# A change to a kernel

A Trainium2 kernel in raw Bass. Each change is traced through the code before it is run; then its result is given, and at the end why.

## The inputs

From the reference program:

~~~python
kernel_name = 'mk_gps_d1_gnn_r8_305a37'
~~~

The reference program's inputs, by name, type and shape:

~~~text
x: float32 [12500, 256]
src: int32 [200000]
dst: int32 [200000]
L0_gnn_weight: float32 [256, 256]
L0_gnn_attn_l: float32 [4, 64]
L0_gnn_attn_r: float32 [4, 64]
L0_mix_Wq: float32 [256, 256]
L0_mix_Wk: float32 [256, 256]
L0_mix_Wv: float32 [256, 256]
L0_mix_Wm: float32 [256, 256]
L0_mix_W1: float32 [512, 512]
L0_mix_W2: float32 [512, 256]
L0_mix_g1: float32 [256]
L0_mix_b1: float32 [256]
L0_mix_g2: float32 [256]
L0_mix_b2: float32 [256]
L0_ffn_sW1: float32 [256, 256]
L0_ffn_sb1: float32 [256]
L0_ffn_sW2: float32 [256, 128]
L0_ffn_sb2: float32 [128]
L0_ffn_sW3: float32 [128, 256]
L0_ffn_sb3: float32 [256]
L0_ffn_eW1: float32 [4, 256, 128]
L0_ffn_eb1: float32 [4, 128]
L0_ffn_eW2: float32 [4, 128, 64]
L0_ffn_eb2: float32 [4, 64]
L0_ffn_eW3: float32 [4, 64, 256]
L0_ffn_eb3: float32 [4, 256]
L0_ffn_gW: float32 [256, 4]
L0_ffn_gb: float32 [4]
~~~

## The kernel

This version passes the check below. Parts that the changes do not touch are left out, as marked.

~~~python
from contextlib import ExitStack
import concourse.bass as bass
from concourse import mybir
F32 = mybir.dt.float32
F32R = mybir.dt.float32r
I32 = mybir.dt.int32
ALU = mybir.AluOpType
ACT = mybir.ActivationFunctionType
AXX = mybir.AxisListType.X
N_NODES = 12500
C = 256
HEADS, HEAD_CH = 4, 64
MIX_HEADS, MIX_CH = 8, 32
EXPERTS, TOPK = 4, 2
LN_EPS, ATT_EPS = 1e-5, 1e-6
P = 128
R = 125
T = 4
GR = R * T
NG = N_NODES // GR
CK = C // P
BANK = 512
XT_W = C + HEADS
XA_W = XT_W + HEADS
KX_W = C + 2
KD_STEP = P + 16
W_AT, W_TOTAL = {}, 0
for _name, _chunks, _cols in (("Wq", 2, 256), ("W1", 4, 512), ("W2", 4, 256), ("sW1", 2, 256), ("sW2", 2, 128),
                              ("sW3", 1, 256), ("eW1", 8, 128), ("eW2", 4, 128), ("eW3", 2, 256)):
    W_AT[_name] = (W_TOTAL, _cols)
    W_TOTAL += _chunks * _cols
SEMAPHORES = (
# ... lines 33 to 44 stand in the diff
    ctx = ExitStack()
    with ctx:
        def sb(name, shape, dt=F32, stack=ctx):
            return stack.enter_context(nc.sbuf_tensor(name, shape, dt))
        S = {name: ctx.enter_context(nc.semaphore("s_" + name)) for name in SEMAPHORES}
        def due(count):
            return not isinstance(count, int) or count > 0
        table_xt = nc.dram_tensor("table_xt", [N_NODES, XT_W], F32)
# ... lines 53 to 58 stand in the diff
            return t[:].rearrange("p j n -> p (j n)")
        src_rows = A["src"][0:N_NODES].rearrange("(g p j) -> g p j", p=R, j=T)
# ... lines 61 to 70 left out
        b2_bc = sb("b2_bc", [R, C])
# ... lines 72 to 75 left out
        e2_bias = sb("e2_bias", [P, 2])
        beats = sb("beats", [R, EXPERTS, 2, EXPERTS])
# ... lines 78 to 84 stand in the diff
        rs = [sb(f"rs_{n}", [R, T]) for n in "xmyzv"]
        nm = [sb(f"nm_{n}", [R, T]) for n in "xmyzv"]
# ... lines 87 to 92 stand in the diff
        attn_bc = sb("attn_bc", [P, 2, C], stack=ctx0)
# ... lines 94 to 101 stand in the diff
        w_raw = sb("w_raw", [P, W_TOTAL], stack=ctx1)
        wk_hi = sb("wk_hi", [P, CK, C], F32R, stack=ctx1)
# ... lines 104 to 106 left out
        x1T_hi = [sb(f"x1T_hi{n}", [P, CK, GR], F32R, stack=ctx1) for n in range(2)]
        x1T_lo = [sb(f"x1T_lo{n}", [P, CK, GR], F32R, stack=ctx1) for n in range(2)]
# ... lines 109 to 117 left out
        xn1 = [sb(f"xn1_{n}", [R, T, C], stack=ctx1) for n in range(2)]
        xr_hi = [sb(f"xr_hi{n}", [R, T, KX_W], F32R, stack=ctx1) for n in range(2)]
# ... lines 120 to 123 left out
        xts = [sb(f"xts{n}", [R, T, XT_W], stack=ctx1) for n in range(2)]
# ... lines 125 to 130 left out
        base = sb("base", [R, T, C])
        xmid = [sb(f"xmid{n}", [R, T, C]) for n in range(2)]
        scaleT = sb("scaleT", [P, GR], F32R)
        mT_hi = sb("mT_hi", [P, CK, GR], F32R)
        mT_lo = sb("mT_lo", [P, CK, GR], F32R)
        pad = sb("pad", [P, P])
        kden = sb("kden", [P, CK, T * KD_STEP])
        den_sel = sb("den_sel", [P, CK, T, P], F32R)
# ... lines 139 to 141 left out
        z_hi = sb("z_hi", [P, CK, GR], F32R)
        z_lo = sb("z_lo", [P, CK, GR], F32R)
        s1_hi = sb("s1_hi", [P, 2, GR], F32R)
        s1_lo = sb("s1_lo", [P, 2, GR], F32R)
        e1_hi = sb("e1_hi", [P, 4, GR], F32R)
        e1_lo = sb("e1_lo", [P, 4, GR], F32R)
        s2_hi = sb("s2_hi", [P, GR], F32R)
        s2_lo = sb("s2_lo", [P, GR], F32R)
        relu = [sb(f"relu{n}", [P, 2, GR]) for n in range(3)]
        gb_bc = sb("gb_bc", [R, EXPERTS])
        logitsT = sb("logitsT", [P, GR])
# ... lines 153 to 158 left out
        rank = sb("rank", [R, T, EXPERTS])
        top_e = sb("top_e", [R, T, EXPERTS])
# ... lines 161 to 166 stand in the diff
        def rowt(b, j):
            return psum[0:R, b + j // 2, (j % 2) * C:(j % 2 + 1) * C]
# ... lines 169 to 174 left out
        def split_mm(pe, out, w, x, first, last):
            (wh, wl), (xh, xl) = w, x
            pe.matmul(out, wh, xh, start=first, stop=False)
            pe.matmul(out, wh, xl, start=False, stop=False)
# ... lines 179 to 187 left out
        def dma16(v, par):
            return 16 * (v // 2 + 1) if isinstance(v, int) else 8 * (v - par) + 16
        def load_idx(sp, v, par):
            sp.dma_start(idx[par][:, 0, :], src_rows[v]).then_inc(S[f"idx{par}"], 16)
            sp.dma_start(idx[par][:, 1, :], dst_rows[v]).then_inc(S[f"idx{par}"], 16)
# ... lines 193 to 204 left out
        def enter_phase2(eng):
            eng.wait_ge(S["p1_pe"], 1)
            eng.wait_ge(S["p1_act"], 1)
            eng.wait_ge(S["p1_dve"], 1)
            eng.wait_ge(S["p1_pool"], 1)
            eng.wait_ge(S["tables"], 1)
        @block.sync
# ... lines 212 to 217 stand in the diff
            sp.dma_start(attn_bc[:, 0, :], A["L0_gnn_attn_r"].rearrange("h d -> (h d)").partition_broadcast(P)).then_inc(
                S["w_first"], 16)
            sp.dma_start(attn_bc[:, 1, :], A["L0_gnn_attn_l"].rearrange("h d -> (h d)").partition_broadcast(P)).then_inc(
                S["w_first"], 16)
            load_x(1, 1, "x")
            sp.wait_ge(S["xn1"], T)
            load_x(2, 0, "x")
            sp.wait_ge(S["zeroed"], 1)
            def load(to, of):
                sp.dma_start(to, of, allow_slow_non_contiguous=True).then_inc(S["w_later"], 16)
            load(wr("Wq", 2), rows_of("L0_mix_Wq"))
# ... lines 229 to 245 left out
            load(b2_bc[:], A["L0_mix_b2"].partition_broadcast(R))
# ... lines 247 to 251 left out
            def phase1(v, par):
                if not isinstance(v, int) or v + 3 < NG:
                    sp.wait_ge(S["xn1"], T * (v + 2))
                    load_x(v + 3, 1 - par, "x")
                elif v + 2 <= NG:
# ... lines 257 to 274 stand in the diff
                if c:
                    if due(i - 1):
                        sp.wait_ge(S["out"], i - 1)
                    sp.dma_start(out_rows[i - 2], flat(xmid[par])).then_inc(S[f"st{par}"], 16)
# ... lines 279 to 289 stand in the diff
        def _(pe):
            def transposes(src, b, done, norm=None, before=0):
                for j in range(T):
                    if norm is not None:
                        pe.wait_ge(S[norm], before + j + 1)
                    for c in range(CK):
                        last = pe.transpose(psum[:, b + c, j * R:(j + 1) * R], src[:, j, c * P:(c + 1) * P],
                                            ident[0:R, 0:R])
                last.then_inc(S[done], 1)
            def tile(t, c, j):
                return t[:, c, j * R:(j + 1) * R]
            def p1_transpose(v, par):
                if due(v):
                    pe.wait_ge(S["x1T"], v)
                transposes(xn1[par], 0, "x1t", "xn1", T * v)
            def p1_k(v, par):
                pe.wait_ge(S["x1T"], v + 1)
# ... lines 307 to 313 left out
            def p1_table(v, par, pair):
                if due(2 * v + pair):
                    pe.wait_ge(S["xts"], 2 * v + pair)
# ... lines 317 to 321 left out
                last.then_inc(S["xt_mm"], 1)
            def p1_kx(v, par, pair, first=False, last=False):
                if pair == 0:
                    pe.wait_ge(S["k_split"], v + 1)
                    pe.wait_ge(S["x_split"], v + 1)
                for j in (2 * pair, 2 * pair + 1):
                    for q in range(CK):
                        end = split_mm(pe, psum[:, 6 + q, 0:KX_W],
                                       (k_hi[par][:, j, q * P:(q + 1) * P], k_lo[par][:, j, q * P:(q + 1) * P]),
                                       (xr_hi[par][:, j, :], xr_lo[par][:, j, :]),
# ... lines 332 to 334 left out
            def phase1(v, par, kx=True, more=True):
                p1_k(v, par)
                if more:
                    p1_transpose(v + 1, 1 - par)
                for pair in range(2):
                    p1_table(v, par, pair)
                    if kx:
                        p1_kx(v - 1, 1 - par, pair, first=isinstance(v, int) and v == 1)
            def hidden(name, chunk, o, b, x, n=CK):
                for c in range(n):
                    last = split_mm(pe, colT(b), (wslice(w_hi, name, chunk + c, o * P, P),
# ... lines 346 to 357 stand in the diff
                for j in range(T):
                    for q in range(CK):
# ... lines 360 to 364 left out
            pe.wait_ge(S["w_split1"], 1)
# ... lines 366 to 368 left out
            phase1(NG - 1, (NG - 1) % 2, more=False)
# ... lines 370 to 372 left out
                    last = pe.matmul(psum[:, 0, o:o + 1], wslice(w_raw, "W1", 2 + c, o * P, P), b1_col[:, c:c + 1],
                                     start=c == 0, stop=c == CK - 1)
# ... lines 375 to 381 stand in the diff
                for q in range(CK):
                    last = pe.transpose(psum[:, 4 + c, q * P:(q + 1) * P], kx[:, q, c * P:(c + 1) * P], ident[:])
            last.then_inc(S["kxt_mm"], 1)
            pe.wait_ge(S["kxT"], 1)
            for q in range(CK):
                for c in range(CK):
                    last = pe.matmul(psum[:, 1, q * P:(q + 1) * P], wv[:, c, q * P:(q + 1) * P],
# ... lines 389 to 395 stand in the diff
            last.then_inc(S["p1_pe"], 1)
            def w1_part(half, o, b, x):
                for c in range(CK):
                    k = 2 * half + c
                    last = split_mm(pe, colT(b), (wslice(w_hi, "W1", k, o * P, P), wslice(w_lo, "W1", k, o * P, P)),
                                    (x[0][:, c, :], x[1][:, c, :]), k == 0, k == 3)
                return last
            def w2_pair(i, pair, c):
# ... lines 404 to 406 left out
                if c:
                    if pair == 1:
                        pe.wait_ge(S["e1_relu"], 4 * (i - 2) + 1)
                    elif due(2 * (i - 1)):
                        pe.wait_ge(S["s1_relu"], 2 * (i - 1))
                for j in (2 * pair, 2 * pair + 1):
                    for k in range(4):
                        last = split_mm(pe, rowt(0, j), (tile(h_hi, k, j), tile(h_lo, k, j)),
# ... lines 415 to 421 stand in the diff
                    for j in range(T):
                        last = pe.transpose(psum[:, 5, j * R:(j + 1) * R], scale_rows[:, j, :], ident[0:R, 0:R])
                    last.then_inc(S["scale_t"], 1)
                def logits_of_z():
                    for c in range(CK):
                        pe.matmul(colT(1), gate_w[:, c, 0, :], z_hi[:, c, :], start=c == 0, stop=False)
                        last = pe.matmul(colT(1), gate_w[:, c, 1, :], z_lo[:, c, :], start=False, stop=c == CK - 1)
                    return last
                def hidden_of_xn():
                    w1_part(0, 0, 4, xT)
                    w1_part(0, 1, 5, xT)
                if b:
# ... lines 434 to 441 stand in the diff
                        w1_part(1, o, 4 + o, mT).then_inc(S["h_mm"], 1)
                if c:
                    if not b:
                        if due(i - 1):
                            pe.wait_ge(S["y"], i - 1)
                    transposes(row_z, 0, "zt", "z_norm", T * (i - 2))
# ... lines 448 to 457 stand in the diff
                    if b:
                        if due(4 * (i - 1) + 2):
# ... lines 460 to 463 left out
                    hidden("sW1", 0, 0, 5, zT).then_inc(S["s1_mm"], 1)
                    logits_of_z().then_inc(S["lg_mm"], 1)
                    hidden("sW1", 0, 1, 0, zT).then_inc(S["s1_mm"], 1)
                if a and not started:
# ... lines 468 to 478 stand in the diff
                            pe.wait_ge(S["s1_relu"], 2 * (i - 2) + 1)
                            for j in range(T):
# ... lines 481 to 483 left out
                        hidden("eW1", 2 * e, 0, 1 + e, zT).then_inc(S["e1_mm"], 1)
# ... lines 485 to 498 left out
                if c:
# ... lines 500 to 503 left out
                    hidden("sW2", 0, 0, 4, (s1_hi, s1_lo)).then_inc(S["s2_mm"], 1)
# ... lines 505 to 521 left out
                if a:
# ... lines 523 to 527 left out
                    pe.wait_ge(S["qz"], i + 1)
                    for j in range(T):
# ... lines 530 to 532 left out
                        if j % 2:
                            last.then_inc(S["m_mm"], 1)
# ... lines 535 to 538 left out
                if c:
# ... lines 540 to 554 left out
                    last.then_inc(S["out_mm"], 1)
# ... lines 556 to 562 left out
            phase2(NG + 1, (NG + 1) % 2, a=False, b=False)
        @block.scalar
        def _(act):
            def normalize(out, src, which, done):
                for j in range(T):
                    act.activation(out[:, j, :], src(j), ACT.Identity, bias=nm[which][:, j:j + 1],
                                   scale=rs[which][:, j:j + 1]).then_inc(S[done], 1)
            def p1_norm(v, par):
                act.wait_ge(S["rs_x1"], v + 1)
                if due(v - 1):
                    act.wait_ge(S["x1t"], v - 1)
                if due(v - 1):
                    act.wait_ge(S["x_split"], v - 1)
                normalize(xn1[par], lambda j: xb[par][:, j, :], LX[par], "xn1")
            def p1_copyT(v, par):
# ... lines 578 to 583 stand in the diff
                if due(v - 1):
                    act.wait_ge(S["k_split"], v - 1)
                act.activation(kf[par][:], rows4(2), ACT.Exp).then_inc(S["k_exp"], 1)
                if more >= 1:
                    p1_copyT(v + 1, 1 - par)
                for pair in range(2):
                    act.wait_ge(S["xt_mm"], 2 * v + pair + 1)
                    if pair == 0:
                        if due(2 * dma16(v - 2, par)):
                            act.wait_ge(S[f"tab{par}"], 2 * dma16(v - 2, par))
                    act.activation(als[par][:, 2 * pair:2 * pair + 2, :], psum[0:R, 4:6, XT_W:XA_W], ACT.Copy)
                    act.activation(xts[par][:, 2 * pair:2 * pair + 2, :], psum[0:R, 4:6, 0:XT_W],
                                   ACT.Copy).then_inc(S["xts"], 1)
                if more >= 2:
# ... lines 598 to 605 left out
            for v in range(NG - 3, NG):
                phase1(v, v % 2, more=NG - 1 - v)
# ... lines 608 to 612 left out
                if v == NG - 1:
                    for c in range(CK):
                        act.activation(wslice(w_hi, "W1", 2 + c), wslice(w_raw, "W1", 2 + c), ACT.Identity,
# ... lines 616 to 632 stand in the diff
            act.wait_ge(S["p1_pe"], 1)
            act.activation(g_hi[:], psum[:, 5, :].rearrange("p (q n) -> p q n", q=CK),
                           ACT.Copy).then_inc(S["g_hi"], 1)
            act.drain().then_inc(S["p1_act"], 1)
            def relu_split(out, hi, b, bias, count, mm, done):
                if due(count):
                    act.wait_ge(S[mm], count)
                act.activation(out, colT(b), ACT.Relu, bias=bias)
                act.activation(hi, colT(b), ACT.Relu, bias=bias).then_inc(S[done], 1)
            def copy_scales(i):
                if due(i - 1):
                    act.wait_ge(S["scale_t"], i - 1)
                act.activation(scaleT[:], colT(5), ACT.Copy).then_inc(S["scaleT"], 1)
            def soft_exp(i, a, c):
                act.wait_ge(S["soft_sub"], i + 1)
                part = slice(0 if c else 1, 2 if a else 1)
                act.activation(soft_e[:, part, :, :], soft[:, part, :, :], ACT.Exp).then_inc(S["soft_exp"], 1)
            def phase2(i, par, a=True, b=True, c=True, started=False):
                if b:
# ... lines 652 to 662 stand in the diff
                    if due(i - 2):
                        act.wait_ge(S["zt"], i - 2)
                    normalize(row_z, lambda j: xmid[par][:, j, :], LZ, "z_norm")
# ... lines 666 to 668 left out
                for o in range(2):
# ... lines 670 to 672 left out
                    if c and o == 0:
                        if due(i - 1):
                            act.wait_ge(S["zt"], i - 1)
                        act.activation(z_hi[:], colT(0, 2), ACT.Copy).then_inc(S["z_hi"], 1)
                if b:
                    if due(2 * (i - 2)):
                        act.wait_ge(S["e1_lo"], 2 * (i - 2))
# ... lines 680 to 689 stand in the diff
                    for o in range(2):
                        relu_split(relu[2][:, o, :], s1_hi[:, o, :], 5 if o == 0 else 0, s1_bias[:, o:o + 1],
                                   2 * (i - 2) + o + 1, "s1_mm", "s1_relu")
                        if o == 0:
                            act.wait_ge(S["lg_mm"], i - 1)
                            act.activation(logitsT[:], colT(1), ACT.Copy).then_inc(S["lg"], 1)
# ... lines 696 to 716 left out
                if a:
                    for q in range(CK):
                        act.wait_ge(S["q_den"], 2 * i + q + 1)
                        act.activation(z_hi[:, q, :], qf[:, q, :], ACT.Copy).then_inc(S["qz_hi"], 1)
                if c:
# ... lines 722 to 726 left out
                    for q in range(2):
                        if due(2 * (i - 2) + q + 1):
                            act.wait_ge(S["e2_mm"], 2 * (i - 2) + q + 1)
                        act.activation(relu[0][:, q, :], colT(2 + q), ACT.Relu,
# ... lines 731 to 733 left out
                    for q in range(2):
                        if due(2 * (i - 2) + q + 1):
                            act.wait_ge(S["e2g"], 2 * (i - 2) + q + 1)
# ... lines 737 to 743 stand in the diff
            enter_phase2(act)
            phase2(0, 0, b=False, c=False, started=True)
            phase2(1, 1, c=False)
            phase2(2, 0)
            steps(act, phase2, 3, NG)
            phase2(NG, NG % 2, a=False)
            phase2(NG + 1, (NG + 1) % 2, a=False, b=False)
        @block.vector
        def _(dve):
            tt, ts, stt = dve.tensor_tensor, dve.tensor_scalar, dve.scalar_tensor_tensor
            def stats(which, tiles, src):
                for j in tiles:
                    dve.bn_stats(bn[which % 4][:, j, :], src(j))
            def aggregate(which, done):
                dve.drain()
                for j in range(T):
                    last = dve.bn_aggr(mv[which][:, j, :], bn[which % 4][:, j, :])
                last.then_inc(S[done], 1)
            def p1_stats(v, par):
                dve.drain()
                if due(dma16(v, par)):
                    dve.wait_ge(S[f"x{par}"], dma16(v, par))
                if due(v - 1):
                    dve.wait_ge(S["rs_x1"], v - 1)
# ... lines 768 to 783 left out
            tt(wx_lo[:], wx_raw[:], wx_hi[:], ALU.subtract).then_inc(S["w_split1"], 1)
            def p1_lowT(v, par):
                dve.wait_ge(S["x1T_hi"], v + 1)
                tt(x1T_lo[par][:], colT(0, 2), x1T_hi[par][:], ALU.subtract).then_inc(S["x1T"], 1)
            def phase1(v, par, more=2):
                if due(v - 1):
                    dve.wait_ge(S["kx"], v - 1)
                dve.wait_ge(S["xn1"], T * (v + 1))
                if isinstance(v, int) and v < 2:
                    dve.wait_ge(S["xr_ones"], 1)
                dve.tensor_copy(xr_hi[par][:, :, 0:C], xn1[par][:]).then_inc(S["xr_hi"], 1)
# ... lines 795 to 799 left out
                stt(kf[par][:], rows4(2), 1.0, kf[par][:], ALU.add, ALU.max).then_inc(S["kf"], 1)
# ... lines 801 to 810 left out
            def small_constants():
# ... lines 812 to 820 left out
                dve.wait_ge(S["zeroed"], 1)
# ... lines 822 to 824 left out
                for n, at in ((0, EXPERTS), (1, 0)):
                    tt(gate_w[:, :, n, at:at + EXPERTS], gw_raw[:], gate_w[:, :, 0, 0:EXPERTS], ALU.subtract)
# ... lines 827 to 831 left out
                ts(w2_nmean[:], w2_nmean[:], -1.0 / C, None, ALU.mult).then_inc(S["w2_mean"], 1)
                tt(out_bias[64:64 + EXPERTS + 1, :], ob_raw[64:64 + EXPERTS + 1, :], ob_hi[64:64 + EXPERTS + 1, :],
                   ALU.subtract)
            def second_parts(n):
                dve.wait_ge(S["w_hi"], n + 1)
                lo, hi = plain_parts[n]
                tt(w_lo[:, lo:hi], w_raw[:, lo:hi], w_hi[:, lo:hi], ALU.subtract).then_inc(S["w_lo"], 1)
                if n == 1:
# ... lines 840 to 855 stand in the diff
                    dve.wait_ge(S["qz_hi"], 2 * i)
                ts(qf[:], colT(6, 2), 0.0, None, ALU.min).then_inc(S["q_min"], 1)
# ... lines 858 to 866 stand in the diff
                else:
# ... lines 868 to 871 left out
            dve.memset(kden[:], 0.0)
# ... lines 873 to 879 stand in the diff
            per = MIX_HEADS // CK
            for q in range(CK):
                for d in (0, 64):
                    at = kden[:, q, :].rearrange("p (j n) -> p j n", j=T)[:, :, d + q * per:d + (q + 1) * per]
                    ts(at, head_mask[:, 0:P:MIX_CH].unsqueeze(1).broadcast_to([P, T, per]), kx[:, q, C:C + 1], None,
                       ALU.mult)
            dve.wait_ge(S["kv_mm"], 1)
            for q in range(CK):
                last = tt(kvT[:, q, :], psum[:, 1, q * P:(q + 1) * P], head_mask[:], ALU.mult)
            last.then_inc(S["kvT"], 1)
            p2_feature(0)
            for q in range(CK):
                for j in range(T):
                    rows = [d + 16 * j + q * per for d in (0, 64)]
                    tt(den_sel[:, q, j, :].rearrange("p (h n) -> p h n", h=per),
                       ident[:, rows[0]:rows[0] + per].unsqueeze(2).broadcast_to([P, per, MIX_CH]),
                       ident[:, rows[1]:rows[1] + per].unsqueeze(2).broadcast_to([P, per, MIX_CH]), ALU.add)
            dve.wait_ge(S["g_hi"], 1)
            tt(g_lo[:], psum[:, 5, :].rearrange("p (q n) -> p q n", q=CK), g_hi[:],
               ALU.subtract).then_inc(S["g_split"], 1)
            dve.drain().then_inc(S["p1_dve"], 1)
            def soft_chain_in(i, par, a, c):
                if a:
                    dve.wait_ge(S[f"gath{par}"], 8 * dma16(i, par))
                    tt(soft[:, 1, :, :], ag[par][:], xg[par][:, :, C:C + HEADS], ALU.add)
# ... lines 905 to 918 left out
                tt(s, s, m.unsqueeze(3).broadcast_to(s.shape), ALU.subtract).then_inc(S["soft_sub"], 1)
# ... lines 920 to 944 left out
            def top_weights(i):
# ... lines 946 to 962 left out
                tt(scale_rows[:, :, 32:32 + EXPERTS], top_e[:], top_hi[:], ALU.subtract).then_inc(S["gate_rows"], 1)
            def one_over_den(i):
                dve.wait_ge(S["den"], i + 1)
                rden = psum[:, 6, P:P + R]
                ts(rden, psum[:, 6, 0:R], ATT_EPS, None, ALU.add)
# ... lines 968 to 972 left out
                tt(rdenT[64:P, 0:R], psum[64:P, 6, P:P + R], rdenT[64:P, 0:R], ALU.subtract).then_inc(S["den_rows"], 1)
            def y_stats_end(i):
                if due(2 * i):
                    dve.wait_ge(S["w2"], 2 * i)
# ... lines 977 to 984 stand in the diff
                dve.drain()
                if due(v):
                    dve.wait_ge(S["base"], v)
                for h in range(HEADS):
                    for j in range(T):
# ... lines 990 to 996 stand in the diff
                        last.then_inc(S["gnn"], 1)
                    dve.drain()
            def phase2(i, par, a=True, b=True, c=True, more=True, started=False):
                if b:
                    residual(i - 1, 1 - par, (0,))
                    if due(i):
                        dve.wait_ge(S["mT_hi"], i)
                    tt(mT_lo[:], colT(0, 2), mT_hi[:], ALU.subtract).then_inc(S["mT"], 1)
                    graph_layer(i - 1, 1 - par)
                if c:
                    if due(i - 1):
                        dve.wait_ge(S["z_hi"], i - 1)
# ... lines 1009 to 1016 stand in the diff
                    soft_chain_in(i, par, a, c)
# ... lines 1018 to 1024 left out
                if b:
                    if due(2 * i - 1):
                        dve.wait_ge(S["w2"], 2 * i - 1)
                    if due(i - 1):
                        dve.wait_ge(S["rs_y"], i - 1)
                    stats(LY, (0, 1), lambda j: rowt(0, j))
                if b and not c:
                    y_stats_end(i)
                if a:
                    for q in range(CK):
                        dve.wait_ge(S["dx"], 2 * i + q + 1)
                        rows = qf[:, q, :].rearrange("p (j n) -> p j n", j=T)
                        tt(rows, rows, psum[:, 6 + q, :].rearrange("p (j n) -> p j n", j=T)[:, :, 0:R],
                           ALU.mult).then_inc(S["q_den"], 1)
                    for q in range(CK):
                        dve.wait_ge(S["qz_hi"], 2 * i + q + 1)
                        last = tt(z_lo[:, q, :], qf[:, q, :], z_hi[:, q, :], ALU.subtract)
# ... lines 1042 to 1049 stand in the diff
                    if due(i - 1):
                        dve.wait_ge(S["gb"], i - 1)
                    for q in range(2):
                        tt(relu[0][:, q, :], relu[0][:, q, :], colT(4 + q), ALU.mult).then_inc(S["e2g"], 1)
                if a:
                    if due(i):
                        dve.wait_ge(S["rs_m"], i)
                    for pair in range(2):
                        dve.wait_ge(S["m_mm"], 2 * i + pair + 1)
                        stats(LM, (2 * pair, 2 * pair + 1), lambda j: rowt(6, j))
                    aggregate(LM, "mv_m")
# ... lines 1061 to 1066 left out
                if b:
                    if due(i):
                        dve.wait_ge(S["rs_y"], i)
                    if due(dma16(i - 3, 1 - par)):
                        dve.wait_ge(S[f"st{1 - par}"], dma16(i - 3, 1 - par))
# ... lines 1072 to 1076 left out
                    if due(i):
                        dve.wait_ge(S["base"], i)
                    tt(xmid[1 - par][:], xmid[1 - par][:], base[:], ALU.add).then_inc(S["xmid"], 1)
# ... lines 1080 to 1088 left out
                if c:
                    if due(i - 1):
                        dve.wait_ge(S["out_mm"], i - 1)
                    tt(xmid[par][:], xmid[par][:], rows4(2), ALU.add).then_inc(S["out"], 1)
            enter_phase2(dve)
            dve.wait_ge(S["masks"], 1)
# ... lines 1095 to 1098 left out
            phase2(2, 0)
            steps(dve, phase2, 3, NG - 1)
            phase2(NG - 1, (NG - 1) % 2, more=False)
            phase2(NG, NG % 2, a=False)
            phase2(NG + 1, (NG + 1) % 2, a=False, b=False)
        @block.gpsimd
        def _(pool):
            ptt, pts = pool.tensor_tensor, pool.tensor_scalar
            def rstd(which, mvs, count, done, plus_one=None):
                if due(count):
                    pool.wait_ge(S[mvs], count)
                ptt(veps[which][:], mv[which][:, :, 1], eps[:], ALU.add)
                pts(nmean[which][:], mv[which][:, :, 0], -1.0, None, ALU.mult)
                pool.drain()
# ... lines 1113 to 1119 stand in the diff
            pool.memset(eps[:], LN_EPS)
# ... lines 1121 to 1127 stand in the diff
            for n in range(2):
                pool.memset(xr_hi[n][:, :, C:C + 1].bitcast(F32), 1.0)
                pool.memset(xr_hi[n][:, :, C + 1:C + 2].bitcast(F32), 0.0)
                last = pool.memset(xr_lo[n][:, :, C:C + 2].bitcast(F32), 0.0)
            last.then_inc(S["xr_ones"], 1)
# ... lines 1133 to 1139 stand in the diff
                    pool.wait_ge(S["kx"], v - 1)
                ptt(xr_lo[par][:, :, 0:C], xn1[par][:], xr_hi[par][:, :, 0:C], ALU.subtract).then_inc(S["x_split"], 1)
                if more:
                    p1_rstd(v + 2, par)
                pool.wait_ge(S["k_hi"], v + 1)
                ptt(k_lo[par][:], kf[par][:], k_hi[par][:], ALU.subtract).then_inc(S["k_split"], 1)
# ... lines 1146 to 1152 left out
            for n, sign in ((0, 1), (1, -1)):
                last = pool.affine_select(out=beats[:, :, n, :], in_=beats[:, :, n, :], compare_op=ALU.is_gt, fill=0.0,
                                          base=0, pattern=[[sign, EXPERTS], [-sign, EXPERTS]], channel_multiplier=0)
# ... lines 1156 to 1171 stand in the diff
                for j in tiles:
                    pool.indirect_dma_start(xg[par][:, j, :], None, table_xt.ap(), bass.IndirectOffsetOnAxis(
# ... lines 1174 to 1176 left out
            def low(out, src, hi, done):
                ptt(out, src, hi, ALU.subtract).then_inc(S[done], 1)
            def phase2(i, par, a=True, b=True, c=True, more=True):
                ahead = a and more and b
                if a:
                    if not isinstance(i, int) or i > 1:
                        gathers(par, (2, 3))
                    else:
                        pool.wait_ge(S[f"idx{par}"], 2 * dma16(i, par))
# ... lines 1186 to 1195 left out
                if b:
                    if due(i):
                        pool.wait_ge(S["t"], i)
                    if due(i):
                        pool.wait_ge(S["gnn"], i)
                    if ahead:
                        pool.wait_ge(S[f"idx{1 - par}"], 2 * dma16(i + 1, 1 - par))
                    bv = base[:].rearrange("p j (h d) -> p j h d", h=HEADS)
                    ptt(bv, bv, gnn[:].unsqueeze(2).broadcast_to([R, T, HEADS, HEAD_CH]),
                        ALU.add).then_inc(S["base"], 1)
# ... lines 1206 to 1215 left out
                    low(s2_lo[:], relu[2][:, 0, :], s2_hi[:], "s2_lo")
                if b:
# ... lines 1218 to 1225 stand in the diff
                    rstd(LM, "mv_m", i + 1, "rs_m")
                if b:
                    if due(T * (i - 1)):
                        pool.wait_ge(S["z_norm"], T * (i - 1))
                    rstd(LZ, "mv_z", i, "rs_z")
            enter_phase2(pool)
            phase2(0, 0, b=False, c=False)
            phase2(1, 1, c=False)
            phase2(2, 0)
            steps(pool, phase2, 3, NG - 1)
            phase2(NG - 1, (NG - 1) % 2, more=False)
            phase2(NG, NG % 2, a=False)
            phase2(NG + 1, (NG + 1) % 2, a=False, b=False)
# ... lines 1239 to 1256 left out
~~~

## The check

Each version is built for the chip and then run in the instruction-level simulator with its race detector on. The run must end, and the outputs must be finite and agree with the reference within bounds. A version can fail by a data race, a semaphore race, a deadlock, NaN or inf, wrong values, a read of memory that it has not written, or a refusal by the build. The simulator fills memory that was never written with NaN and refuses most reads of bytes that still belong to an earlier tile. The race detector takes semaphore waits and drains, with what follows from them, as order. Queue order serves between TensorE's matmuls and transposes, except in the row-tile case below; on another engine it does not order a compute instruction's write after an earlier compute instruction's read, whatever the distance. It also counts as data races, when nothing orders them, two engines on one PSUM bank and 32-partition quadrant, reads included; two matmuls from different row tiles of one tiling mode into one bank and quadrant; and two Pool instructions in which different Q7 cores both read or both write the same 16 partitions, the cores being counted from each operand's start partition. A wait on an engine's compute instruction covers its earlier compute instructions. Most reads of SBUF or PSUM bytes last written under another tensor's name are refused, padding included.

## Change 1, to the kernel above

~~~diff
--- before.py
+++ after.py
@@ -33,12 +33,12 @@
     "base", "den", "den_rows", "dx", "e1_lo", "e1_mm", "e1_relu", "e2_hi", "e2_lo", "e2_mm", "e2_relu", "e2g",
     "g_hi", "g_split", "gate_rows", "gates", "gath0", "gath1", "gb", "gnn", "gw", "h_lo", "h_mm", "h_relu", "hb_mm", "ident", "lg", "lg_mm", "lt_mm",
     "idx0", "idx1", "k_exp", "k_hi", "k_mm", "k_split", "kf", "kvT", "kv_mm", "kx", "kxT", "kxs", "kxt_mm", "mT",
-    "mT_hi", "m_mm", "m_norm", "masks", "mt", "mv_m", "mv_x", "mv_x1", "mv_y", "mv_z", "out", "out_mm", "p1_act",
-    "p1_dve", "p1_pe", "p1_pool", "q", "q_den", "q_exp", "q_min", "q_mm", "qz", "qz_hi", "rs_m", "rs_x", "rs_x1", "rs_y",
+    "mT_hi", "m_mm", "m_norm", "masks", "mt", "mv_m", "mv_x1", "mv_y", "mv_z", "out", "out_mm", "p1_act",
+    "p1_dve", "p1_pe", "p1_pool", "q", "q_den", "q_exp", "q_min", "q_mm", "qz", "qz_hi", "rs_m", "rs_x1", "rs_y",
     "rs_z", "s1_lo", "s1_mm", "s1_relu", "s2_lo", "s2_mm", "s2_relu", "scaleT", "scale_t", "soft_exp", "soft_sub",
     "st0", "st1", "t", "tab0", "tab1", "tables", "top_exp", "w2", "w2_mean", "w_first", "w_hi", "w_later", "w_lo",
-    "w_split1", "x0", "x1", "x1T", "x1T_hi", "x1t", "xT", "xT_hi", "x_norm", "x_split", "xmid", "xn1", "xr_hi",
-    "xr_ones", "xt2", "xt_mm", "xts", "y", "y0", "y1", "zT", "z_hi", "z_norm", "zeroed", "zt",
+    "w_split1", "xT_free", "xl0", "xl1", "xo0", "xo1", "x0", "x1", "x1T", "x1T_hi", "x1t", "x_split", "xmid", "xn1", "xr_hi",
+    "xr_ones", "xt_mm", "xts", "y", "y0", "y1", "zT", "z_hi", "z_norm", "zeroed", "zt",
 )
 FIRST_LOADS, LATER_LOADS = 4, 29
 def gps_layer(nc, A):
@@ -53,6 +53,9 @@
         table_al = nc.dram_tensor("table_al", [N_NODES, HEADS], F32)
         xt_rows = table_xt.ap().rearrange("(g p j) n -> g p (j n)", p=R, j=T)
         al_rows = table_al.ap().rearrange("(g p j) n -> g p (j n)", p=R, j=T)
+        xT_hi_rows = nc.dram_tensor("xT_hi_table", [NG, P, CK * GR], F32).ap()
+        xT_lo_rows = nc.dram_tensor("xT_lo_table", [NG, P, CK * GR], F32).ap()
+        rn_rows = nc.dram_tensor("rn_table", [NG, R, 2 * T], F32).ap()
         x_rows = A["x"].rearrange("(g p j) n -> g p (j n)", p=R, j=T)
         out_rows = A["out"].rearrange("(g p j) n -> g p (j n)", p=R, j=T)
         def flat(t):
@@ -78,7 +81,8 @@
         neg_half = sb("neg_half", [R, T])
         eps = sb("eps", [R, T])
         scale_rows = sb("scale_rows", [R, T, P])
-        rs1 = [sb(f"rs1_{n}", [R, T]) for n in range(2)]
+        rn1 = [sb(f"rn1_{n}", [R, 2, T]) for n in range(2)]
+        rn2 = [sb(f"rn2_{n}", [R, 2, T]) for n in range(2)]
         xb = [sb(f"xb{n}", [R, T, C]) for n in range(2)]
         bn = [sb(f"bn_{n}", [R, T, 6]) for n in "xmyz"]
         mv = [sb(f"mv_{n}", [R, T, 2]) for n in "xmyzv"]
@@ -87,6 +91,8 @@
         veps = [sb(f"veps_{n}", [R, T]) for n in "xmyzv"]
         nmean = [sb(f"nmean_{n}", [R, T]) for n in "xmyzv"]
         LX, LM, LY, LZ = (0, 4), 1, 2, 3
+        for n in range(2):
+            nm[LX[n]] = rn1[n][:, 1, :]
         ctx0 = ExitStack()
         wk_raw = sb("wk_raw", [P, CK, C], stack=ctx0)
         wx_raw = sb("wx_raw", [P, CK, XA_W], stack=ctx0)
@@ -94,8 +100,8 @@
         attn_prod = sb("attn_prod", [P, 2, CK, C], stack=ctx0)
         ctx0.close()
         row_n = sb("row_n", [R, T, C])
-        xT_hi = sb("xT_hi", [P, CK, GR], F32R)
-        xT_lo = sb("xT_lo", [P, CK, GR], F32R)
+        xT_hi0 = sb("xT_hi0", [P, CK, GR], F32R)
+        xT_lo0 = sb("xT_lo0", [P, CK, GR], F32R)
         qf = sb("qf", [P, CK, GR])
         idx = [sb(f"idx{n}", [R, 2, T], I32) for n in range(2)]
         ctx1 = ExitStack()
@@ -161,6 +167,8 @@
         top_s = sb("top_s", [R, T])
         top_hi = sb("top_hi", [R, T, EXPERTS], F32R)
         gnn = sb("gnn", [R, T, HEAD_CH])
+        xT_hi = [xT_hi0, sb("xT_hi1", [P, CK, GR], F32R)]
+        xT_lo = [xT_lo0, sb("xT_lo1", [P, CK, GR], F32R)]
         psum = ctx.enter_context(nc.psum_tensor("psum", [P, 8, BANK], F32))
         def colT(b, n=None):
             return psum[:, b, 0:GR] if n is None else psum[:, b:b + n, 0:GR]
@@ -212,6 +220,16 @@
         def _(sp):
             def load_x(v, par, prefix):
                 sp.dma_start(flat(xb[par]), x_rows[v]).then_inc(S[f"{prefix}{par}"], 16)
+            def store_xT(v, par):
+                sp.wait_ge(S["x1T"], v + 1)
+                sp.dma_start(xT_hi_rows[v], flat(x1T_hi[par]).bitcast(F32)).then_inc(S[f"xo{par}"], 16)
+                sp.dma_start(xT_lo_rows[v], flat(x1T_lo[par]).bitcast(F32)).then_inc(S[f"xo{par}"], 16)
+                sp.dma_start(rn_rows[v], flat(rn1[par])).then_inc(S[f"xo{par}"], 16)
+            def load_xT(v, par):
+                sp.dma_start(flat(xT_hi[par]).bitcast(F32), xT_hi_rows[v]).then_inc(S[f"xl{par}"], 16)
+                sp.dma_start(flat(xT_lo[par]).bitcast(F32), xT_lo_rows[v]).then_inc(S[f"xl{par}"], 16)
+            def load_rn(v, par):
+                sp.dma_start(flat(rn2[par]), rn_rows[v]).then_inc(S[f"y{par}"], 16)
             load_x(0, 0, "x")
             sp.dma_start(wk_raw[:], rows_of("L0_mix_Wk")).then_inc(S["w_first"], 16)
             sp.dma_start(wx_raw[:, :, 0:C], rows_of("L0_gnn_weight")).then_inc(S["w_first"], 16)
@@ -257,18 +275,33 @@
                     sp.wait_ge(S["xn1"], T * (v + 2))
                     load_x((v + 3) % 2, (v + 3) % 2, "y")
                     load_idx(sp, (v + 3) % 2, (v + 3) % 2)
+                if isinstance(v, int) and v == NG - 3:
+                    sp.wait_ge(S["xo0"], 3 * dma16(NG - 3, 0))
+                    load_xT(0, 0)
+                    load_rn(0, 0)
+                if isinstance(v, int) and v == NG - 2:
+                    sp.wait_ge(S["xo1"], 3 * dma16(NG - 2, 1))
+                    load_rn(1, 1)
+                if not isinstance(v, int) or v + 1 < NG:
+                    store_xT(v + 1, 1 - par)
                 sp.wait_ge(S["xts"], 2 * (v + 1))
                 sp.dma_start(xt_rows[v], flat(xts[par])).then_inc(S[f"tab{par}"], 16)
                 sp.dma_start(al_rows[v], flat(als[par])).then_inc(S[f"tab{par}"], 16)
+            store_xT(0, 0)
             steps(sp, phase1, 0, NG - 5)
             for v in range(NG - 5, NG):
                 phase1(v, v % 2)
             sp.wait_ge(S["tab0"], 32 * ((NG + 1) // 2))
             sp.wait_ge(S["tab1"], 32 * (NG // 2))
             sp.nop().then_inc(S["tables"], 1)
+            sp.wait_ge(S["xo0"], 3 * dma16(NG - 1, 0))
             enter_phase2(sp)
+            load_xT(1, 1)
             sp.dma_start(gb_bc[:], A["L0_ffn_gb"].partition_broadcast(R)).then_inc(S["gw"], 16)
-            def phase2(i, par, a=True, c=True, more=True):
+            def phase2(i, par, a=True, c=True, more=True, next_xT=True):
+                if next_xT:
+                    sp.wait_ge(S["xT_free"], i)
+                    load_xT(i + 1, 1 - par)
                 if a and more:
                     sp.wait_ge(S[f"gath{par}"], 8 * dma16(i, par))
                     load_idx(sp, i + 2, par)
@@ -279,11 +312,12 @@
                 if a and more:
                     sp.wait_ge(S["t"], i + 1)
                     load_x(i + 2, par, "y")
-            phase2(0, 0, c=False)
+                    load_rn(i + 2, par)
+            phase2(0, 0, c=False, next_xT=False)
             phase2(1, 1, c=False)
             steps(sp, phase2, 2, NG - 2)
             for i in range(NG - 2, NG + 2):
-                phase2(i, i % 2, a=i < NG, more=False)
+                phase2(i, i % 2, a=i < NG, more=False, next_xT=i + 1 < NG)
             sp.wait_ge(S["st0"], 16 * ((NG + 1) // 2))
             sp.wait_ge(S["st1"], 16 * (NG // 2))
         @block.tensor
@@ -346,12 +380,10 @@
                                                   wslice(w_lo, name, chunk + c, o * P, P)),
                                     (x[0][:, c, :], x[1][:, c, :]), c == 0, c == n - 1)
                 return last
-            def p2_transpose_x(i):
-                transposes(row_n, 2, "xt2", "x_norm", T * i)
-            def p2_q(i):
-                pe.wait_ge(S["xT"], i + 1)
+            def p2_q(i, par):
+                pe.wait_ge(S[f"xl{par}"], 2 * dma16(i, par))
                 for q in range(CK):
-                    last = hidden("Wq", 0, q, 6 + q, (xT_hi, xT_lo))
+                    last = hidden("Wq", 0, q, 6 + q, (xT_hi[par], xT_lo[par]))
                 last.then_inc(S["q_mm"], 1)
             def p2_den(i):
                 pe.wait_ge(S["q"], i + 1)
@@ -375,7 +407,6 @@
             last.then_inc(S["hb_mm"], 1)
             for pair in range(2):
                 p1_kx(NG - 1, (NG - 1) % 2, pair, last=True)
-            p2_transpose_x(0)
             pe.wait_ge(S["kxs"], 1)
             pe.wait_ge(S["xts"], 2 * NG)
             for c in range(CK):
@@ -389,7 +420,7 @@
                                      kxT[:, c, q * P:(q + 1) * P], start=c == 0, stop=c == CK - 1)
             last.then_inc(S["kv_mm"], 1)
             pe.wait_ge(S["w_lo"], 2)
-            p2_q(0)
+            p2_q(0, 0)
             pe.wait_ge(S["kvT"], 1)
             for q in range(CK):
                 last = pe.matmul(psum[:, 5, q * C:(q + 1) * C], kvT[:, q, :], wm[:, q, :], start=True, stop=True)
@@ -415,7 +446,8 @@
                                         (wslice(w_hi, "W2", k), wslice(w_lo, "W2", k)), k == 0, k == 3)
                 last.then_inc(S["w2"], 1)
             def phase2(i, par, a=True, b=True, c=True, started=False):
-                xT, mT, zT = (xT_hi, xT_lo), (mT_hi, mT_lo), (z_hi, z_lo)
+                xT, mT, zT = (xT_hi[par], xT_lo[par]), (mT_hi, mT_lo), (z_hi, z_lo)
+                xT_old = (xT_hi[1 - par], xT_lo[1 - par])
                 def transpose_scales():
                     if due(i - 1):
                         pe.wait_ge(S["gate_rows"], i - 1)
@@ -434,8 +466,8 @@
                     if due(i - 1):
                         pe.wait_ge(S["y"], i - 1)
                     transposes(row_n, 0, "mt", "m_norm", T * (i - 1))
-                    w1_part(0, 2, 6, xT)
-                    w1_part(0, 3, 7, xT)
+                    w1_part(0, 2, 6, xT_old)
+                    w1_part(0, 3, 7, xT_old).then_inc(S["xT_free"], 1)
                     if due(i):
                         pe.wait_ge(S["mT"], i)
                     for o in range(2):
@@ -448,10 +480,6 @@
                 if b:
                     for o in range(2, 4):
                         w1_part(1, o, 4 + o, mT).then_inc(S["h_mm"], 1)
-                if a and not started:
-                    if due(i - 2):
-                        pe.wait_ge(S["out"], i - 2)
-                    p2_transpose_x(i)
                 if c:
                     if due(i - 1):
                         pe.wait_ge(S["zT"], i - 1)
@@ -468,11 +496,10 @@
                     if b:
                         if due(4 * (i - 1) + 4):
                             pe.wait_ge(S["h_relu"], 4 * (i - 1) + 4)
-                    p2_q(i)
-                if c:
-                    if not a:
-                        if due(i - 2):
-                            pe.wait_ge(S["out"], i - 2)
+                    p2_q(i, par)
+                if c:
+                    if due(i - 2):
+                        pe.wait_ge(S["out"], i - 2)
                     pe.wait_ge(S["lg"], i - 1)
                     for e in range(EXPERTS):
                         if e == 2:
@@ -578,6 +605,8 @@
                 act.wait_ge(S["x1t"], v + 1)
                 if due(2 * (v - 1)):
                     act.wait_ge(S["xt_mm"], 2 * (v - 1))
+                if due(3 * dma16(v - 2, par)):
+                    act.wait_ge(S[f"xo{par}"], 3 * dma16(v - 2, par))
                 act.activation(x1T_hi[par][:], colT(0, 2), ACT.Copy).then_inc(S["x1T_hi"], 1)
             def phase1(v, par, more=2):
                 act.wait_ge(S["k_mm"], v + 1)
@@ -616,17 +645,9 @@
                                        scale=g1_col[:, c:c + 1])
                 lo, hi = plain_parts[v - (NG - 3)]
                 act.activation(w_hi[:, lo:hi], w_raw[:, lo:hi], ACT.Copy).then_inc(S["w_hi"], 1)
-            def p2_norm_x(i, par):
-                act.wait_ge(S["rs_x"], i + 1)
-                normalize(row_n, lambda j: xb[par][:, j, :], LX[par], "x_norm")
-            def p2_copy_xT(i):
-                act.wait_ge(S["xt2"], i + 1)
-                act.activation(xT_hi[:], colT(2, 2), ACT.Copy).then_inc(S["xT_hi"], 1)
             def p2_exp(i):
                 act.wait_ge(S["q_min"], i + 1)
                 act.activation(qf[:], qf[:], ACT.Exp).then_inc(S["q_exp"], 1)
-            p2_norm_x(0, 0)
-            p2_copy_xT(0)
             act.wait_ge(S["kxt_mm"], 1)
             act.activation(kxT[:], psum[:, 4:6, 0:C], ACT.Copy).then_inc(S["kxT"], 1)
             p2_exp(0)
@@ -652,11 +673,6 @@
                     if due(i):
                         act.wait_ge(S["mt"], i)
                     act.activation(mT_hi[:], colT(0, 2), ACT.Copy).then_inc(S["mT_hi"], 1)
-                if a and not started:
-                    if b:
-                        if due(i):
-                            act.wait_ge(S["mt"], i)
-                    p2_norm_x(i, par)
                 if c:
                     if due(i - 1):
                         act.wait_ge(S["rs_z"], i - 1)
@@ -680,10 +696,6 @@
                     for o in range(2, 4):
                         relu_split(relu[1][:, o - 2, :], h_hi[:, o, :], 4 + o, h_bias[:, o:o + 1],
                                    4 * (i - 1) + o + 1, "h_mm", "h_relu")
-                        if o == 2 and a:
-                            p2_copy_xT(i)
-                elif a and not started:
-                    p2_copy_xT(i)
                 if c:
                     if due(i - 2):
                         act.wait_ge(S["s2_lo"], i - 2)
@@ -737,7 +749,6 @@
                         act.activation(h_hi[:, q, :], relu[0][:, q, :], ACT.Copy).then_inc(S["e2_hi"], 1)
                 if a:
                     act.wait_ge(S["rs_m"], i + 1)
-                    act.wait_ge(S["xt2"], i + 1)
                     normalize(row_n, lambda j: rowt(6, j), LM, "m_norm")
                 if a and not c:
                     soft_exp(i, a, c)
@@ -840,16 +851,6 @@
                     for k in range(4):
                         stt(wslice(w_lo, "W2", k), wslice(w_raw, "W2", k), w2_nmean[:, k:k + 1],
                             wslice(w_hi, "W2", k), ALU.add, ALU.subtract)
-            def x_stats(v, par):
-                if due(dma16(v, par)):
-                    dve.wait_ge(S[f"y{par}"], dma16(v, par))
-                if due(v - 1):
-                    dve.wait_ge(S["rs_x"], v - 1)
-                stats(LX[par], range(T), lambda j: xb[par][:, j, :])
-                aggregate(LX[par], "mv_x")
-            def p2_lowT(i):
-                dve.wait_ge(S["xT_hi"], i + 1)
-                tt(xT_lo[:], colT(2, 2), xT_hi[:], ALU.subtract).then_inc(S["xT"], 1)
             def p2_feature(i):
                 dve.wait_ge(S["q_mm"], i + 1)
                 if due(2 * i):
@@ -858,9 +859,6 @@
                 dve.wait_ge(S["q_exp"], i + 1)
                 stt(qf[:], colT(6, 2), 0.0, qf[:], ALU.max, ALU.add).then_inc(S["q"], 1)
             for v in range(NG - 3, NG):
-                if v == NG - 1:
-                    dve.wait_ge(S["rs_x1"], NG)
-                    x_stats(0, 0)
                 phase1(v, v % 2, more=NG - 1 - v)
                 if v == NG - 3:
                     small_constants()
@@ -873,7 +871,6 @@
             for c in range(CK):
                 stt(wslice(w_lo, "W1", 2 + c), wslice(w_raw, "W1", 2 + c), g1_col[:, c:c + 1],
                     wslice(w_hi, "W1", 2 + c), ALU.mult, ALU.subtract)
-            p2_lowT(0)
             dve.wait_ge(S["hb_mm"], 1)
             dve.tensor_copy(h_bias[:], psum[:, 0, 0:4])
             dve.drain()
@@ -977,8 +974,11 @@
                 stats(LY, (2, 3), lambda j: rowt(0, j))
                 aggregate(LY, "mv_y")
             def residual(v, par, tiles):
+                if 0 in tiles:
+                    if due(2 * dma16(v, par)):
+                        dve.wait_ge(S[f"y{par}"], 2 * dma16(v, par))
                 for j in tiles:
-                    last = stt(base[:, j, :], xb[par][:, j, :], rs1[par][:, j:j + 1], b2_bc[:], ALU.mult, ALU.add)
+                    last = stt(base[:, j, :], xb[par][:, j, :], rn2[par][:, 0, j:j + 1], b2_bc[:], ALU.mult, ALU.add)
                 if T - 1 in tiles:
                     last.then_inc(S["t"], 1)
             def graph_layer(v, par):
@@ -990,7 +990,7 @@
                         part = xg[par][:, j, h * HEAD_CH:(h + 1) * HEAD_CH]
                         al = soft_e[:, 1, j, h:h + 1]
                         if h == 0:
-                            last = ts(gnn[:, j, :], part, al, nm[LX[par]][:, j:j + 1], ALU.mult, ALU.add)
+                            last = ts(gnn[:, j, :], part, al, rn2[par][:, 1, j:j + 1], ALU.mult, ALU.add)
                         else:
                             last = stt(gnn[:, j, :], part, al, gnn[:, j, :], ALU.mult, ALU.add)
                     if h == HEADS - 1:
@@ -1009,8 +1009,6 @@
                     tt(z_lo[:], colT(0, 2), z_hi[:], ALU.subtract).then_inc(S["zT"], 1)
                 if b:
                     residual(i - 1, 1 - par, (1, 2, 3))
-                if a and not started:
-                    p2_lowT(i)
                 if a and not started:
                     p2_feature(i)
                 if c:
@@ -1042,8 +1040,6 @@
                     last.then_inc(S["qz"], 1)
                 if b and c:
                     y_stats_end(i)
-                if a and more:
-                    x_stats(i + 1, 1 - par)
                 if c:
                     if due(2 * (i - 1)):
                         dve.wait_ge(S["e2_relu"], 2 * (i - 1))
@@ -1113,7 +1109,7 @@
                 ptt(rs[which][:], veps[which][:], neg_half[:], ALU.pow)
                 pool.drain()
                 if plus_one is not None:
-                    pts(plus_one[:], rs[which][:], 1.0, None, ALU.add)
+                    pts(plus_one, rs[which][:], 1.0, None, ALU.add)
                 ptt(nm[which][:], nmean[which][:], rs[which][:], ALU.mult).then_inc(S[done], 1)
             pool.memset(ident[:], 0.0)
             pool.memset(neg_half[:], -0.5)
@@ -1121,7 +1117,7 @@
             pool.drain()
             pool.affine_select(out=ident[:], in_=ident[:], compare_op=ALU.not_equal, fill=1.0, base=0,
                                pattern=[[-1, P]], channel_multiplier=1).then_inc(S["ident"], 1)
-            rstd(LX[0], "mv_x1", 1, "rs_x1")
+            rstd(LX[0], "mv_x1", 1, "rs_x1", plus_one=rn1[0][:, 0, :])
             pool.memset(ew2_raw, 0.0)
             pool.memset(gate_w[:].bitcast(F32), 0.0)
             pool.memset(out_bias[:].bitcast(F32), 0.0).then_inc(S["zeroed"], 1)
@@ -1133,7 +1129,9 @@
             def p1_rstd(v, par):
                 if due(T * (v - 1)):
                     pool.wait_ge(S["xn1"], T * (v - 1))
-                rstd(LX[par], "mv_x1", v + 1, "rs_x1")
+                if due(3 * dma16(v - 2, par)):
+                    pool.wait_ge(S[f"xo{par}"], 3 * dma16(v - 2, par))
+                rstd(LX[par], "mv_x1", v + 1, "rs_x1", plus_one=rn1[par][:, 0, :])
             def phase1(v, par, more=True):
                 pool.wait_ge(S["xr_hi"], v + 1)
                 if due(v - 1):
@@ -1156,16 +1154,7 @@
             last.then_inc(S["masks"], 1)
             phase1(1, 1)
             steps(pool, phase1, 2, NG - 3)
-            def rs_of_x(v, par):
-                if due(v - 1):
-                    pool.wait_ge(S["t"], v - 1)
-                if due(v - 1):
-                    pool.wait_ge(S["gnn"], v - 1)
-                rstd(LX[par], "mv_x", v + 1, "rs_x", plus_one=rs1[par])
             for v in range(NG - 3, NG):
-                if v == NG - 1:
-                    pool.wait_ge(S["xn1"], T * NG)
-                    rs_of_x(0, 0)
                 phase1(v, v % 2, more=v + 2 < NG)
             pool.drain().then_inc(S["p1_pool"], 1)
             def gathers(par, tiles):
@@ -1218,8 +1207,6 @@
                     if due(i - 1):
                         pool.wait_ge(S["y"], i - 1)
                     rstd(LY, "mv_y", i, "rs_y")
-                if a and more:
-                    rs_of_x(i + 1, 1 - par)
                 if a:
                     if due(T * i):
                         pool.wait_ge(S["m_norm"], T * i)
~~~

### Trace

1. Hunks in order.
- Semaphores: `x_norm`, `xT`, `xT_hi`, `xt2`, `mv_x`, `rs_x` go; `xT_free`, `xl0/1`, `xo0/1` come.
- DRAM: `xT_hi_rows`, `xT_lo_rows`, `rn_rows`.
- SBUF: `rs1` becomes `rn1`, `rn2` [125,2,4]; `nm[0]`, `nm[4]` become views of `rn1`; `xT_hi/lo` become pairs, the second half allocated after `gnn`.
- SP: `store_xT`, `load_xT`, `load_rn`; phase 1 stores group v+1; tail waits; phase 2 loads of xT and rn.
- PE: the x transposes into banks 2,3 go; `p2_q` waits `xl`; W1 parts 2,3 read `xT_old` and raise `xT_free`; the `out` wait moves.
- ACT: `p1_copyT` waits `xo`; x normalise and xT copy go, and the `xt2` wait before `row_n`.
- DVE: `x_stats`, `p2_lowT` go; `residual` waits `y`, reads `rn2`; `graph_layer` reads `rn2`.
- Pool: `plus_one` is an AP; `p1_rstd` waits `xo`; `rs_of_x` goes.

2. Shapes. NG = 25. `flat(rn1)` is [125, 8], as is `rn_rows[v]`. `flat(x1T_hi)` is [128, 1000], as is `xT_hi_rows[v]`. Both DMA sides are F32 through `bitcast`, so nothing is cast on SP. `nm[which][:, j:j+1]` on a 2-D view is legal. Closed.

3. Does each store read finished data? `store_xT(v)` waits `x1T` >= v+1. That DVE subtract waits `x1T_hi`, ACT waits `x1t`, PE waits `xn1`, ACT waits `rs_x1`; the Pool `pts(plus_one, ...)` precedes the instruction that raises `rs_x1`. Both halves of `rn1` are covered.

4. Are the sources rewritten early in phase 1? v=2: ACT waits `xo0` >= 3*dma16(0,0) = 48, exactly three stores of group 0. DVE's `x1T_lo` write follows through `x1T_hi`. Pool has the same wait for `rn1`. v=0,1: dma16(-2,0) = 0 and dma16(-1,1) = 0, so none is due. v=24: 3*dma16(22,0) = 576, thus the stores of group 22. Closed by `act.wait_ge(S[f"xo{par}"], ...)`.

5. Deadlock in phase 1? SP `phase1(v)` waits `x1T` >= v+2 before storing the tables of v. PE's `p1_transpose(v + 1, 1 - par)` and ACT's `p1_copyT(v+1)` stand before the table steps. ACT's wait there needs the store of v-1, which SP issued in trip v-2. DVE's call of `p1_lowT` is in an omitted line, but it must precede the next `p1_k`, which waits for it. No cycle on the printed lines.

6. Loads for phase 2. v=22: `xo0` >= 3*192 = 576; store 22 was issued in trip 21 and store 24 is not yet issued, so 576 is exact. Then `load_xT(0,0)`, `load_rn(0,0)`. v=23: `xo1` >= 576, then `load_rn(1,1)`. `xT_hi0` covers old ctx0 bytes; SP has by then waited on DVE, ACT and PE products far past the weight preparation. Closed.

7. `y` counts. Group 0: one `load_x` and one `load_rn`, 32 = 2*dma16(0,0). Group 2: 64 = 2*32. Waits take only full totals. Is `rn2[par]` overwritten before `graph_layer` reads it? SP waits `t` >= i+1; DVE raises `t` in `residual(i-1, ..., (1,2,3))`, after `graph_layer(i - 1, 1 - par)` in its stream, and that wait covers earlier DVE instructions. Closed.

8. `xT` pairs. SP trip 1: `xT_free` >= 1, raised by PE trip 1 after the last `xT_old` read of group 0, then `load_xT(2,0)`. Trip 23 loads group 24 with `xT_free` >= 23; trip 24 has `next_xT` false. `p2_q(2,0)` waits 2*dma16(2,0) = 64, matching two loads of two DMAs. SP trip i-1 needs `t` >= i-1 from its previous trip, produced by DVE trip i-1, before PE trip i needs the load. No cycle.

9. Removed waits. `row_n`: ACT's m normalise for i follows its own `mt` >= i wait in branch b. Banks 2,3: no transposes remain between, and `pe.wait_ge(S["out"], i - 2)` still precedes the experts at `1 + e`. Banks 6,7 in `p2_q(0,0)`: PE has passed `kxs`; for later i it has `h_relu` 4*(i-1)+4. Pool `xg`: the `t` and `gnn` waits in branch b remain. Closed.

10. The last store's source. Group 24 is stored in SP trip 23 from `x1T_hi[0]`, `x1T_lo[0]`, both on `ctx1`. Who waits for its completion, `xo0` = 3*208 = 624? The tail reads:
`sp.nop().then_inc(S["tables"], 1)` then `sp.wait_ge(S["xo0"], 3 * dma16(NG - 1, 0))` then `enter_phase2(sp)`.
The release of the other engines, `eng.wait_ge(S["tables"], 1)`, comes before the `xo0` wait. ACT and Pool have seen `xo0` only to 576. Does the `tab0` wait cover it? Those are later DMAs with another semaphore; the Trainium skill's DMA page says completion is not FIFO per issuing engine, so here the `tab0` count does not prove the earlier stores of `x1T_hi` and `x1T_lo` complete.

11. Are these bytes reused? `ctx1` starts with `w_raw` (26624 B), `wk_hi` (2048) and three omitted lines, by use `wk_lo`, `wx_hi`, `wx_lo` (about 6272), so `x1T_hi0` sits near 34944 to 38944. The close of `ctx1` is in an omitted line; the ctx0 pattern and the four `p1_*` waits indicate it stands before `base`. From the same start: `base`, `xmid` 12288; `scaleT` to 14288; `mT` pair to 22288; `pad` 22800; `kden` 27408; `den_sel` 31504; three omitted lines; then `z_hi`, `z_lo`, 8000 B. With no more than 7440 B in those lines, `z_hi` or `z_lo` meets `x1T_hi0`; with more, the omitted buffers would cover it themselves.

12. Is the first `z_hi`/`z_lo` write ordered after `xo0` by another path? In `phase2(0)` ACT writes `act.activation(z_hi[:, q, :], qf[:, q, :], ACT.Copy)` after `q_den`, from `dx`, from `den_sel` and `q`. `p2_q(0,0)` waits `xl0` >= 32, issued at trip 22 before the store of group 24. `load_xT(1,1)` does follow the 624 wait, but PE sees `xl1` only in `p2_q(1,1)`. So nothing orders the trip 0 writes of `z_hi` and `z_lo` after the DMA's read.

13. Weighing. Counts, shapes and dependencies of the new round trip close. One fault stands: `tables` is raised before the final `xo0` wait, so phase 2 writes overlaid SBUF while group 24's store has no completion known to the writer. The pair is unordered whatever the timing, so a detector working by order would report it. The remaining doubt is the omitted layout and how DMA queue order is credited. The forecast is a data race.

Verdict before the run: it fails with a data race (chance of passing: 24 in 100).

### Result

The version failed with a data race.

~~~text
RaceCondition: Single-core race (core 0)
WRITE(den_sel) without proper synchronization with prior op READ(x1T_hi0) that updates s_xo0 to 592, but this WRITE only waited on s_xo0 >= 576. The prior op is SDMA packets on HWDGE queue of SP (qSPDynamicHW) engines 0,1,2,3,4,5,6,7,8,9,10,11,12,13,14,15 (#186 on engine 0).
Prior Instruction I-215 :  SP DMACopy wait:S[s_x1T]>=25 out=[dt.float32@xT_hi_table_set+3072000:[[1000, 128], [1, 1000]]] in=[dt.float32@x1T_hi0_set:[[1000, 128], [1, 1000]]] queue=qSPDynamicHW mode=Copy oob_is_err=True cce_op=AluOpType.bypass single_packet=False ant_dge_precooked=True  update:S[s_xo0]+=16
Current Instruction I-3384 : DVE TensorTensor out=[dt.float32r@den_sel_set+768:[[1024, 128], [1, 128]]] in=[dt.float32@ident_set+36:[[128, 128], [1, 4], [0, 32]], dt.float32@ident_set+100:[[128, 128], [1, 4], [0, 32]]] op=AluOpType.add 
~~~

## Trying a fix

The message pairs the DVE write of `den_sel` at element 768 (q=1, j=2) with SP's store of `x1T_hi0` at `x1T` >= 25. That is group 24: table offset 3072000 = 24*128000. It raises `xo0` from 576 to 592; all three stores reach 3*dma16(24,0) = 624. The writer knows only 576, from the waits for group 22. Steps 10 to 12 missed this writer: DVE builds `den_sel` before raising `p1_dve`, so before `enter_phase2`. Moving SP's wait ahead of `tables` would therefore not cure it. The added `store_xT` gave the old buffer a reader nobody in the tail awaits. DVE must take 624 before its first tail buffer, `kden`. ACT's `kxT` write also precedes `enter_phase2`; its place is not printed, so it gets the same guard.

~~~diff
--- before.py
+++ after.py
@@ -649,4 +649,5 @@
                 act.wait_ge(S["q_min"], i + 1)
                 act.activation(qf[:], qf[:], ACT.Exp).then_inc(S["q_exp"], 1)
+            act.wait_ge(S["xo0"], 3 * dma16(NG - 1, 0))
             act.wait_ge(S["kxt_mm"], 1)
             act.activation(kxT[:], psum[:, 4:6, 0:C], ACT.Copy).then_inc(S["kxT"], 1)
@@ -868,4 +869,5 @@
             dve.wait_ge(S["kx"], NG)
             dve.tensor_copy(kx[:], psum[:, 6:8, 0:KX_W]).then_inc(S["kxs"], 1)
+            dve.wait_ge(S["xo0"], 3 * dma16(NG - 1, 0))
             dve.memset(kden[:], 0.0)
             for c in range(CK):
~~~

The full count 624 orders all three group 24 stores before the tail writes, and `p1_dve` hands that order to every engine that calls `enter_phase2`. Store 24 needs only `xn1`, `x1T` and `xts` counts that both engines raise earlier, so no cycle appears. Group 23's `xo1` wait stands before store 24 is issued and should follow. The remaining risk is a second fault in the phase 2 reloads or unprinted layout. Chance of passing: 72 in 100.

The patched version passed the check.

The run confirms that the patch cures the fault; it was not run on a chip. The ACT wait, a guess at an unprinted place of `kxT`, is not proven needed. `kden` need not wait, since its earlier memset was not reported: a DVE wait directly before the `den_sel` loop is another place. "nobody in the tail awaits" is false: SP waits for 624. Store 24 needs not "only" those counts, but SP's waits for `xo0` >= 576 and `xo1` >= 576 too, which earlier stores satisfy.

## Why change 1 failed

The deciding rule, from the Trainium skill's DMA page, is that only the full completion count of a DMA shows that its data has moved. Before the change no DMA read `x1T_hi` or `x1T_lo`; their readers were compute engines, whose order the tail inherited through the semaphores it already waited for. A chip could be harmed: a late read would store `den_sel` values as part of group 24's `xT_hi`.

The trace in hindsight. The forecast was right, but the writer and gate it named were wrong. Step 10 decided it: group 24's store, its missing full count, and the last count seen.

Step 11 is false in placing `den_sel` "to 31504", clear of `x1T_hi0`; the two overlap, from byte 3072 of `den_sel` or later. The step rested on omitted lines and a guess that `base` starts where `ctx1` did.

Step 13 is false in "so phase 2 writes overlaid SBUF" as the place of the reported fault: that write precedes `p1_dve`.

Step 11's overlap of `z_hi` and `z_lo` with `x1T_hi0`, on which step 12 builds, stays unproved. The patched version still raises `tables` before SP's wait, but the new DVE wait before `p1_dve` orders those writes too. Step 5 also leaned on an omitted line.

To carry over. When a change adds a DMA that reads a buffer whose bytes are later reused under another name, find the first write to those bytes on every engine, including setup before the phase barrier, and check that each is ordered after the full count of every DMA that reads them.
